# A change to a kernel

A Trainium2 kernel in raw Bass. Each change is traced through the code before it is run; then its result is given, and at the end why.

## The inputs

From the reference program:

~~~python
kernel_name = 'mk_adj_ffn_d2_adj_r2_713ed9'
~~~

The reference program's inputs, by name, type and shape:

~~~text
x: float32 [2048, 128]
adj: int32 [2048, 2048]
L0_gnn_W_gcn: float32 [127, 127]
L0_gnn_W_att: float32 [128, 128]
L0_gnn_a_att: float32 [256, 1]
L0_ffn_weight: float32 [128, 128]
L0_ffn_bias: float32 [128]
L1_gnn_W: float32 [128, 128]
L1_gnn_a: float32 [256, 1]
L1_ffn_Wq_pk: float32 [128, 1024]
L1_ffn_pk_keys: float32 [2, 128, 8, 64]
L1_ffn_Wq: float32 [128, 1024]
L1_ffn_keys_table: float32 [131072, 128]
L1_ffn_values_table: float32 [131072, 128]
L1_ffn_Wo: float32 [1024, 128]
~~~

## The kernel

This version passes the check below. Parts that the changes do not touch are left out, as marked.

~~~python
from contextlib import ExitStack
import concourse.bass as bass
from concourse import mybir
F32 = mybir.dt.float32
BF16 = mybir.dt.bfloat16
I32 = mybir.dt.int32
U32 = mybir.dt.uint32
ALU = mybir.AluOpType
ACT = mybir.ActivationFunctionType
X = mybir.AxisListType.X
P = 128
N = 2048
T = N // P
D = 128
G = 4
GT = T // G
GC = N // G
HEADS = 8
NKEY = 128
TOPK = 16
DK = D // 2
NKV = NKEY * NKEY
QSCALE = float(D) ** -0.5
LN_EPS = 1e-5
MASK_FILL = -9e15
CAUSAL_FILL = -1e30
LOWEST = -3.0e38
ARC_MIN = 1.0 + 1e-7
ARC_ROOT = 4.8828128e-4
NORM2_MIN = 1e-30
MIN_NORM = 1e-15
LNS_EPS = 1e-8
ALPHA = 0.2
RING = 4
QUARTERS = 4
QK = TOPK // QUARTERS
AHEAD = 4
ROW_SLOTS = (3, 6)
OUT_BANKS = ((0, 1, 5, 6), (1, 5, 6))
TURN_BANKS = (2, 3, 4)
GROUPS = [(0, 1), (1, 4), (4, 8), (8, 12), (12, 16)]
GROUP_AT = {13: 0, 23: 1, 43: 2, 58: 3}
QUERY_AT = {15: 0, 25: 1, 37: 2, 50: 3}
SIM_AT = {17: 0, 27: 1, 39: 2, 52: 3}
ELU_AT = {7: 0, 17: 1, 34: 2, 50: 3}
NORM_AT = {10: 0, 20: 1, 37: 2, 55: 3}
BEST_AT = {32: 0, 46: 1, 60: 2}
EARLY_ELU_AT = {28: 0, 44: 1, 60: 2}
WIDE_BANKS = (1, 2, 3, 0)
STAIRS = [(0, 1, 16), (1, 1, 8), (2, 2, 5), (4, 4, 3), (8, 8, 1)]
NCAND = sum(n * w for _, n, w in STAIRS)
class Count:
    def __init__(self):
        self.n = 0
    def one(self):
        self.n += 1
        return 1
def build(nc, x_d, adj_d, wg_d, watt_d, aatt_d, wffn_d, bffn_d, wgat_d, agat_d, wpkq_d, pkk_d, table_d, wo_d, out_d):
    with ExitStack() as ctx:
        def sb(name, shape, dt=F32):
            return ctx.enter_context(nc.sbuf_tensor(name, shape, dt))
        def sem(name):
            return ctx.enter_context(nc.semaphore(name))
        ps = ctx.enter_context(nc.psum_tensor("ps", [P, 8, 512], F32))
        xs = sb("xs", [P, T, D])
        aT = sb("aT", [P, N])
        work = sb("work", [P, 5 * N])
        ring = sb("ring", [P, RING, TOPK, 2 * D])
        staged = sb("staged", [P, 3, N], I32)
        prow = sb("prow", [P, 3, N])
# ... lines 71 to 83 left out
        def prow_of(layer, t):
            s = t % ROW_SLOTS[layer]
            return prow[:, s, :] if s < 3 else stagedf[:, s - 3, :]
        kv = work[:, 0:2 * N].rearrange("p (t c) -> p t c", t=T)
        kT = work[:, 2 * N:3 * N]
        prob = work[:, 3 * N:5 * N].rearrange("p (s n) -> p s n", s=2)
        ident = sb("ident", [P, P])
# ... lines 91 to 117 left out
        qpk = sb("qpk", [P, P])
        qT = sb("qT", [P, 8, P])
        sim = sb("sim", [P, 2, 2 * NKEY])
        simr = sb("simr", [P, 2, NKEY])
        pos = sb("pos", [P, 2, TOPK], U32)
        half = sb("half", [P, 2, 2, TOPK])
        cand = sb("cand", [P, 2, NCAND])
        candr = sb("candr", [P, NCAND])
        best = sb("best", [P, 2, TOPK])
        bpos = sb("bpos", [P, TOPK], U32)
        bposf = sb("bposf", [P, TOPK])
        pick = sb("pick", [P, TOPK, NCAND])
        rowf = sb("rowf", [P, TOPK])
        rows = sb("rows", [P, RING, TOPK], U32)
        nbest = sb("nbest", [P, 2])
        wexp = sb("wexp", [P, 2, TOPK])
        wsum = sb("wsum", [P, 2])
        wrec = sb("wrec", [P, 2])
        wgt = sb("wgt", [P, 4, TOPK])
        hoff = sb("hoff", [P, 1])
        acc = sb("acc", [P, 2, 2 * D])
        fin = sb("fin", [P, 4, D])
        acc_ps = ps[:, 0, 0:2 * D]
        iota_ps = ps[:, 0, 2 * D:2 * D + NCAND]
        cand_ps = ps[:, 0, 3 * D:3 * D + NCAND]
        nmax = sb("nmax", [P, 2])
        psum_row = sb("psum_row", [P, 4])
        prec = sb("prec", [P, 4])
        oT = sb("oT", [P, P])
        in_w, in_wg, in_fold, in_adj = sem("in_w"), sem("in_wg"), sem("in_fold"), [sem(f"in_adj{i}") for i in range(3)]
        in_x = [sem(f"in_x{i}") for i in range(G)]
        fold_full, fold_sb, norm_ok = sem("fold_full"), sem("fold_sb"), sem("norm_ok")
        u_full, u_copied, squares_ok, elu_ok = sem("u_full"), sem("u_copied"), sem("squares_ok"), sem("elu_ok")
        s_raw, s2c_ok, factor_ok, bias_ok = sem("s_raw"), sem("s2c_ok"), sem("factor_ok"), sem("bias_ok")
        abs_full, sig_ok = sem("abs_full"), sem("sig_ok")
        const_pool = sem("const_pool")
        wg_zero, const_ok, sign_ok = sem("wg_zero"), sem("const_ok"), sem("sign_ok")
        staged_free, dve_done = sem("staged_free"), sem("dve_done")
        to_act, from_act = sem("to_act"), sem("from_act")
        rows_ready, tr_full, tr_sb = sem("rows_ready"), sem("tr_full"), sem("tr_sb")
        prep_sb = sem("prep_sb")
        abs_ready, sgn_full, sgn_sb = sem("abs_ready"), sem("sgn_full"), sem("sgn_sb")
        t_ready, v_ready, lr_ready = sem("t_ready"), sem("v_ready"), sem("lr_ready")
        p_ready, p_used, pt_full, pt_sb = sem("p_ready"), sem("p_used"), sem("pt_full"), sem("pt_sb")
        hp_full, hp_free = sem("hp_full"), sem("hp_free")
        h_full, h_sb, s2_full, s2_sb = sem("h_full"), sem("h_sb"), sem("s2_full"), sem("s2_sb")
        bank7_free, act_ln = sem("bank7_free"), sem("act_ln")
        head_in, head_used, wo_in, wo_used = sem("head_in"), sem("head_used"), sem("wo_in"), sem("wo_used")
        qp_full, qp_sb, sim_full, sim_sb, sim_free = sem("qp_full"), sem("qp_sb"), sem("sim_full"), sem("sim_sb"), sem("sim_free")
        best_ready, wexp_ready, rows_full = sem("best_ready"), sem("wexp_ready"), sem("rows_full")
        gathered = [[sem(f"gathered{i}_{q}") for q in range(QUARTERS)] for i in range(RING)]
        slot_free = sem("slot_free")
        kv_full, kt_full, kt_sb = sem("kv_full"), sem("kt_full"), sem("kt_sb")
        s_full, nmax_full, prob_full = sem("s_full"), sem("nmax_full"), sem("prob_full")
        ot_full, ot_sb, proj_full, bank1_free = sem("ot_full"), sem("ot_sb"), sem("proj_full"), sem("bank1_free")
        out_ready, out_done = sem("out_ready"), sem("out_done")
        block = ctx.enter_context(nc.Block())
        @block.sync
        def _(sp):
            x_t = x_d.rearrange("(t p) d -> p t d", p=P)
            for g in range(G):
                sp.dma_start(xs[:, g * GT:(g + 1) * GT, :], x_t[:, g * GT:(g + 1) * GT, :]).then_inc(in_x[g], 16)
            sp.wait_ge(in_fold, 16 * 4)
            sp.wait_ge(in_w, 16 * 3)
            for t in range(T):
                if t >= 3:
                    sp.wait_ge(staged_free, t - 2)
                sp.dma_start(staged[:, t % 3, :], adj_d[t * P:(t + 1) * P, :]).then_inc(in_adj[t % 3], 16)
            def load_head(h):
                sp.dma_start(wpkq[:, :], wpkq_d[h]).then_inc(head_in, 16)
                sp.dma_start(keyd[0:DK, 0:NKEY], pkk_d[h, 0:DK, :]).then_inc(head_in, 16)
                sp.dma_start(keyd[DK:2 * DK, NKEY:2 * NKEY], pkk_d[h, DK:2 * DK, :]).then_inc(head_in, 16)
# ... lines 190 to 206 left out
        def _(pool):
# ... lines 208 to 216 left out
                                    base=0, pattern=[[-1, P]], channel_multiplier=1).then_inc(const_pool, 1)
            nc.gpsimd.iota(iota[:, :], pattern=[[1, NCAND]], base=0, channel_multiplier=0,
                           allow_small_or_imprecise_dtypes=True).then_inc(const_pool, 1)
            pool.wait_ge(const_pool, 7)
            pool.sem_inc(const_ok, 1)
            for g in range(G):
                pool.wait_ge(norm_ok, G + g + 1)
                part = xs[:, g * GT:(g + 1) * GT, :]
                nc.gpsimd.tensor_tensor(part, part, bffn[:, :].unsqueeze(1).to_broadcast([P, GT, D]), ALU.add).then_inc(bias_ok, 1)
            def gather(t):
                pool.wait_ge(rows_full, 1)
                pool.sem_inc(rows_full, -1)
                pool.wait_ge(slot_free, 1)
                pool.sem_inc(slot_free, -1)
                for k in range(TOPK):
                    nc.gpsimd.indirect_dma_start(
                        ring[:, t % RING, k, :], None, table_d,
                        bass.IndirectOffsetOnAxis(ap=rows[:, t % RING, k:k + 1], axis=0),
                    ).then_inc(gathered[t % RING][k // QK], 16)
            with pool.Fori(0, HEADS):
                for t in range(T):
                    gather(t)
        @block.vector
        def _(dve):
            v = nc.vector
            c = Count()
            S = [sc[:, i, :] for i in range(24)]
            def bc(a, w):
                return a.unsqueeze(2).to_broadcast([P, T, w])
            def ask():
                dve.wait_ge(from_act, 1)
                dve.sem_inc(from_act, -1)
            def moments(lo, hi):
                for t in range(lo, hi):
                    v.bn_stats(stats[:, t, :], xs[:, t, :]).then_inc(dve_done, c.one())
            def variance(lo, hi):
                dve.wait_ge(dve_done, c.n)
                for t in range(lo, hi):
                    v.bn_aggr(mv[:, t, :], stats[:, t, :]).then_inc(dve_done, c.one())
                dve.wait_ge(dve_done, c.n)
                v.tensor_scalar(S[0][:, lo:hi], mv[:, lo:hi, 1], LN_EPS, None, ALU.add).then_inc(to_act, 1)
            def inverse(lo, hi):
                var, tmp, r = S[0][:, lo:hi], S[1][:, lo:hi], S[2][:, lo:hi]
                ask()
                v.tensor_tensor(tmp, var, r, ALU.mult).then_inc(dve_done, c.one())
                dve.wait_ge(dve_done, c.n)
                v.tensor_tensor(tmp, tmp, r, ALU.mult).then_inc(dve_done, c.one())
                dve.wait_ge(dve_done, c.n)
                v.tensor_scalar(tmp, tmp, -0.5, 1.5, ALU.mult, ALU.add).then_inc(dve_done, c.one())
                dve.wait_ge(dve_done, c.n)
                v.tensor_tensor(r, r, tmp, ALU.mult).then_inc(dve_done, c.one())
                dve.wait_ge(dve_done, c.n)
            def normalize(lo, hi):
                for t in range(lo, hi):
                    ins = v.tensor_scalar(xn[:, t, :], xs[:, t, :], mv[:, t, 0:1], S[2][:, t:t + 1],
                                         ALU.subtract, ALU.mult)
                    if t % GT == GT - 1:
                        ins.then_inc(norm_ok, 1)
                    else:
                        ins.then_inc(dve_done, c.one())
            for h in range(2):
# ... lines 278 to 286 left out
            dve.wait_ge(norm_ok, G)
            v.tensor_scalar(S[5], xn[:, :, 0], ARC_MIN, None, ALU.max).then_inc(dve_done, c.one())
            dve.wait_ge(dve_done, c.n)
            v.tensor_scalar(S[6], S[5], 1.0, None, ALU.subtract).then_inc(dve_done, c.one())
            dve.wait_ge(dve_done, c.n)
            v.scalar_tensor_tensor(S[4], S[5], 1.0, S[6], ALU.add, ALU.mult).then_inc(dve_done, c.one())
            dve.wait_ge(in_w, 16 * 3)
            v.scalar_tensor_tensor(wabs[:, :], wffn[:, :], -1.0, wffn[:, :], ALU.mult, ALU.max).then_inc(dve_done, c.one())
            dve.wait_ge(dve_done, c.n)
            v.tensor_scalar(wabs[:, :], wabs[:, :], LNS_EPS, None, ALU.add).then_inc(prep_sb, 1)
            dve.wait_ge(squares_ok, G)
            v.tensor_scalar(S[3], S[3], NORM2_MIN, None, ALU.max).then_inc(to_act, 1)
            def tangent_squares(g):
                dve.wait_ge(u_full, g + 1)
                v.tensor_copy(s2b[:, g * GC:(g + 1) * GC], ps[:, g, :]).then_inc(u_copied, 1)
                dve.wait_ge(u_copied, g + 1)
                for i in range(GT):
                    t = g * GT + i
                    v.tensor_tensor_reduce(hB[:, t, 1:D], s2t[:, t, 1:D], s2t[:, t, 1:D], 1.0, 0.0,
                                           ALU.mult, ALU.add, S[10][:, t:t + 1]).then_inc(dve_done, c.one())
# ... lines 307 to 319 left out
            dve.wait_ge(dve_done, c.n)
            v.tensor_scalar(S[15], S[15], NORM2_MIN, None, ALU.max).then_inc(to_act, 1)
            dve.wait_ge(s_raw, 1)
            v.tensor_copy(sraw[:, :, :], ps[:, 0, 0:2 * T].rearrange("p (t k) -> p t k", t=T)).then_inc(dve_done, c.one())
# ... lines 324 to 331 left out
            v.tensor_tensor(S[12], S[11], S[11], ALU.mult).then_inc(to_act, 1)
            v.tensor_scalar(S[22], S[11], MIN_NORM, None, ALU.max).then_inc(dve_done, c.one())
            v.tensor_tensor(S[23], S[13], S[10], ALU.mult).then_inc(dve_done, c.one())
            dve.wait_ge(dve_done, c.n)
# ... lines 336 to 338 left out
            ask()
            v.tensor_scalar(S[6], S[1], ARC_MIN, None, ALU.max).then_inc(dve_done, c.one())
            dve.wait_ge(dve_done, c.n)
            v.scalar_tensor_tensor(S[7], S[11], ARC_ROOT, S[6], ALU.max, ALU.add).then_inc(to_act, 1)
# ... lines 343 to 345 left out
            def columns():
                for g in range(G):
                    dve.wait_ge(s2_full, 1)
                    dve.sem_inc(s2_full, -1)
                    v.tensor_copy(s2b[:, g * GC:(g + 1) * GC], ps[:, WIDE_BANKS[g], :]).then_inc(dve_done, c.one())
                dve.wait_ge(dve_done, c.n)
                dve.sem_inc(s2_sb, 1)
# ... lines 353 to 355 left out
            def masked(layer, t):
# ... lines 357 to 375 left out
                else:
# ... lines 377 to 380 left out
                    dve.wait_ge(dve_done, c.n)
                    v.tensor_scalar(nb[:, col], mm[:, col], -1.0, None, ALU.mult).then_inc(dve_done, c.one())
                    if t % RING == RING - 1:
                        dve.sem_inc(slot_free, 1)
            def leaky(t):
                dve.wait_ge(v_ready, 1)
                dve.sem_inc(v_ready, -1)
                row = prow_of(1, t)
                v.scalar_tensor_tensor(row, row, ALPHA, row, ALU.mult, ALU.max).then_inc(lr_ready, 1)
            def collect(layer, t):
                dve.wait_ge(hp_full, 1)
                dve.sem_inc(hp_full, -1)
                v.reciprocal(rinv[:, t:t + 1], rsum[:, t:t + 1]).then_inc(dve_done, c.one())
                dve.wait_ge(dve_done, c.n)
                v.tensor_scalar(u[:, t, :], ps[:, OUT_BANKS[layer][t % len(OUT_BANKS[layer])], 0:D], rinv[:, t:t + 1], None, ALU.mult).then_inc(dve_done, c.one())
                dve.wait_ge(dve_done, c.n)
                dve.sem_inc(hp_free, 1)
            def rows_done(layer):
                dve.wait_ge(p_used, ROW_SLOTS[layer])
                dve.sem_inc(p_used, -ROW_SLOTS[layer])
            def early_elu_in(g):
                cols = slice(g * GC, (g + 1) * GC)
                v.tensor_scalar(hT[:, cols], uf[:, cols], 0.0, None, ALU.min).then_inc(to_act, 1)
            def early_elu_out(g):
                cols = slice(g * GC, (g + 1) * GC)
                ask()
                v.scalar_tensor_tensor(uf[:, cols], hT[:, cols], -1.0, uf[:, cols], ALU.add, ALU.max).then_inc(elu_ok, 1)
# ... lines 408 to 424 left out
            def elu_in(g):
                lo, hi = GROUPS[g]
                v.tensor_scalar(fin[:, 0:hi - lo, :], u[:, lo:hi, :], 0.0, None, ALU.min).then_inc(to_act, 1)
            def elu_out(g):
                lo, hi = GROUPS[g]
# ... lines 430 to 440 left out
                dve.wait_ge(dve_done, c.n)
                v.tensor_scalar(S[0][:, lo:hi], mv[:, lo:hi, 1], LN_EPS, None, ALU.add).then_inc(to_act, 1)
            def normal(g):
                lo, hi = GROUPS[g]
# ... lines 445 to 462 left out
            dve.wait_ge(squares_ok, 2 * G + 2)
            v.tensor_scalar(S[4], S[3], 1.0, None, ALU.add).then_inc(dve_done, c.one())
            dve.wait_ge(dve_done, c.n)
            v.tensor_scalar(S[3], S[3], NORM2_MIN, None, ALU.max).then_inc(to_act, 1)
            ask()
            v.tensor_scalar(S[6], S[8], ARC_MIN, None, ALU.max).then_inc(dve_done, c.one())
            dve.wait_ge(dve_done, c.n)
            v.scalar_tensor_tensor(S[13], S[7], ARC_ROOT, S[6], ALU.max, ALU.add).then_inc(to_act, 1)
# ... lines 471 to 489 left out
            dve.wait_ge(squares_ok, 2 * G + 4)
            v.tensor_scalar(S[3], S[3], NORM2_MIN, None, ALU.max).then_inc(to_act, 1)
            ask()
            v.reciprocal(S[20], S[17]).then_inc(dve_done, c.one())
# ... lines 494 to 514 left out
            for g in range(G):
                cols = slice(g * GC, (g + 1) * GC)
                dve.wait_ge(abs_full, g + 1)
                v.tensor_scalar(hT[:, cols], hT[:, cols], LNS_EPS, None, ALU.add).then_inc(abs_ready, 1)
            for g in range(G):
                cols = slice(g * GC, (g + 1) * GC)
# ... lines 521 to 538 left out
            def settle():
                dve.wait_ge(dve_done, c.n)
            def find_start(t):
                s = t % 2
                dve.wait_ge(sim_sb, 1)
                dve.sem_inc(sim_sb, -1)
                dve.sem_inc(sim_free, 1)
                v.max(half[:, 0, 0, 0:8], sim[:, s, 0:NKEY])
                v.max(half[:, 1, 0, 0:8], sim[:, s, NKEY:2 * NKEY]).then_inc(dve_done, c.one())
            def find_replace(t):
                s = t % 2
                for p in range(2):
                    one = sim[:, s, p * NKEY:(p + 1) * NKEY]
                    v.match_replace(simr[:, p, :], half[:, p, 0, 0:8], one, LOWEST)
                    v.max_index(pos[:, p, 0:8], half[:, p, 0, 0:8], one)
            def find_second(t):
                for p in range(2):
                    v.max(half[:, p, 0, 8:16], simr[:, p, :])
            def find_index(t):
                for p in range(2):
                    v.max_index(pos[:, p, 8:16], half[:, p, 0, 8:16], simr[:, p, :])
            def find_rows(t):
                v.tensor_copy(half[:, 0, 1, :], pos[:, 0, :])
                v.tensor_scalar(half[:, 1, 1, :], pos[:, 1, :], float(NKEY), hoff[:, 0:1], ALU.mult, ALU.add)
            def find_pairs(t):
                at = 0
                for i0, n, w in STAIRS:
                    out = cand[:, :, at:at + n * w].rearrange("p c (i j) -> p c i j", i=n)
                    first = half[:, 0, :, i0:i0 + n].unsqueeze(3).to_broadcast([P, 2, n, w])
                    second = half[:, 1, :, 0:w].unsqueeze(2).to_broadcast([P, 2, n, w])
                    v.tensor_tensor(out, first, second, ALU.add)
                    at += n * w
            def find_best(t):
                v.tensor_copy(cand_ps, cand[:, 1, :])
                v.max(best[:, t % 2, 0:8], cand[:, 0, :])
            def find_best_replace(t):
                v.match_replace(candr[:, :], best[:, t % 2, 0:8], cand[:, 0, :], LOWEST)
                v.max_index(bpos[:, 0:8], best[:, t % 2, 0:8], cand[:, 0, :])
                v.tensor_scalar(nbest[:, t % 2:t % 2 + 1], best[:, t % 2, 0:1], -1.0, None, ALU.mult)
            def find_best_second(t):
                v.max(best[:, t % 2, 8:16], candr[:, :]).then_inc(best_ready, 1)
            def find_best_index(t):
                v.tensor_copy(bposf[:, 0:8], bpos[:, 0:8])
                v.max_index(bpos[:, 8:16], best[:, t % 2, 8:16], candr[:, :]).then_inc(dve_done, c.one())
            def look_up_1(t):
                v.tensor_copy(bposf[:, 8:16], bpos[:, 8:16]).then_inc(dve_done, c.one())
            def look_up_2(t):
                v.tensor_tensor(pick[:, :, :], bposf[:, :].unsqueeze(2).to_broadcast([P, TOPK, NCAND]),
                                iota_ps.unsqueeze(1).to_broadcast([P, TOPK, NCAND]), ALU.is_equal).then_inc(dve_done, c.one())
            def look_up_3(t):
                v.tensor_tensor(pick[:, :, :], pick[:, :, :],
                                cand_ps.unsqueeze(1).to_broadcast([P, TOPK, NCAND]), ALU.mult).then_inc(dve_done, c.one())
            def look_up_4(t):
                v.tensor_reduce(rowf[:, :], pick[:, :, :], X, ALU.add).then_inc(dve_done, c.one())
            def look_up_5(t):
                v.tensor_copy(rows[:, t % RING, :], rowf[:, :]).then_inc(rows_full, 1)
            def weigh_1(t):
                dve.wait_ge(wexp_ready, 1)
                dve.sem_inc(wexp_ready, -1)
                v.reciprocal(wrec[:, t % 2:t % 2 + 1], wsum[:, t % 2:t % 2 + 1])
            def weigh_2(t):
                v.tensor_scalar(wgt[:, t % 4, :], wexp[:, t % 2, :], wrec[:, t % 2:t % 2 + 1], None, ALU.mult)
            def sum_rows(t, k):
                row, w = ring[:, t % RING, k, :], wgt[:, t % 4, k:k + 1]
                if k == 0:
                    return v.tensor_scalar(acc_ps, row, w, None, ALU.mult)
                out = acc_ps if k < TOPK - 1 else kv[:, t, :] if t > 0 else acc[:, 0, :]
                return v.scalar_tensor_tensor(out, row, w, acc_ps, ALU.mult, ALU.add)
            def score_max(t):
                dve.wait_ge(s_full, 1)
                dve.sem_inc(s_full, -1)
                v.reduce_max(nmax[:, t % 2:t % 2 + 1],
                             ps[:, 4:8, :].rearrange("p b n -> p (b n)")[:, 0:(t + 1) * P], X,
                             negate=True).then_inc(nmax_full, 1)
            def add_out_1(t):
                dve.wait_ge(proj_full, 1)
                dve.sem_inc(proj_full, -1)
                v.reciprocal(prec[:, t % 4:t % 4 + 1], psum_row[:, t % 4:t % 4 + 1])
            def add_out_2(t):
                if t == T - 1:
                    dve.sem_inc(wo_used, 1)
                v.scalar_tensor_tensor(xs[:, t, :], ps[:, 1, P:2 * P], prec[:, t % 4:t % 4 + 1], xs[:, t, :],
                                       ALU.mult, ALU.add).then_inc(bank1_free, 1)
            def landed(h, t, q):
                dve.wait_ge(gathered[t % RING][q], h * (16 * QK * (T // RING)) + 16 * QK * (t // RING + 1))
            def sum_even(t, k):
                sum_rows(t, k).then_inc(dve_done, c.one())
            def sum_odd(t, k):
                settle()
                sum_rows(t, k).then_inc(dve_done, c.one())
                settle()
            def find_halves(t):
                find_start(t)
                if t == 0:
                    v.tensor_copy(iota_ps, iota[:, :])
                settle()
                for f in (find_replace, find_second, find_index):
                    f(t)
                    v.drain()
            def find_all(t):
                for f in (find_rows, find_pairs, find_best, find_best_replace, find_best_second):
                    f(t)
                    v.drain()
                for f in (find_best_index, look_up_1, look_up_2, look_up_3, look_up_4):
                    f(t)
                    settle()
                look_up_5(t)
            def step(h, t, first, last):
                a = (t + AHEAD) % T
                find = not (last and t >= T - AHEAD)
                prev = not (first and t == 0)
                out = not (first and t < 2)
                weigh = not (last and t >= T - AHEAD + 1)
                if t == T - AHEAD and find:
                    v.tensor_scalar(hoff[:, :], hoff[:, :], float(NKV), None, ALU.add)
                if find:
                    find_start(a)
                settle()
                if last and t == T - 1:
                    score_max(t - 1)
                landed(h, t, 0)
                sum_even(t, 0)
# ... lines 661 to 670 left out
                if find:
                    find_second(a)
                if prev and (t - 1) % T < 8:
                    score_max((t - 1) % T)
                sum_odd(t, 3)
                landed(h, t, 1)
                sum_even(t, 4)
                if find:
                    find_index(a)
                if prev and (t - 1) % T >= 8 and not (last and t == T - 1):
                    score_max((t - 1) % T)
                sum_odd(t, 5)
                sum_even(t, 6)
# ... lines 684 to 689 left out
                sum_even(t, 8)
                if find:
                    find_pairs(a)
                if weigh:
                    weigh_2((t + AHEAD - 1) % T)
                sum_odd(t, 9)
                sum_even(t, 10)
                if find:
                    find_best(a)
                sum_odd(t, 11)
                landed(h, t, 3)
                sum_even(t, 12)
                if find:
                    find_best_replace(a)
                sum_odd(t, 13)
                sum_even(t, 14)
                if find:
                    find_best_second(a)
                settle()
                if t == 0:
                    sum_rows(t, TOPK - 1).then_inc(dve_done, c.one())
                    settle()
                else:
                    sum_rows(t, TOPK - 1).then_inc(kv_full, 1)
                    v.drain()
                dve.sem_inc(slot_free, 1)
                if find:
                    find_best_index(a)
                    settle()
                    look_up_1(a)
                    settle()
                    look_up_2(a)
                    settle()
                    look_up_3(a)
                    settle()
                    look_up_4(a)
                    settle()
                    look_up_5(a)
                if last and t == T - 1:
                    settle()
                    dve.sem_inc(out_ready, 1)
            def weigh(t):
                weigh_1(t)
                v.drain()
                weigh_2(t)
            dve.sem_inc(sim_free, 1)
# ... lines 736 to 790 left out
            elu_out(4)
            normal(4)
            settle()
            dve.sem_inc(dve_done, -c.n)
            c.n = 0
            for t in range(T):
                step(0, t, True, False)
            settle()
            dve.sem_inc(dve_done, -c.n)
            c.n = 0
            with dve.Fori(1, HEADS - 1) as h:
                for t in range(T):
                    step(h, t, False, False)
                settle()
                dve.sem_inc(dve_done, -c.n)
                c.n = 0
            for t in range(T):
                step(HEADS - 1, t, False, True)
            score_max(T - 1)
            add_out_1(T - 2)
            v.drain()
            add_out_2(T - 2)
            add_out_1(T - 1)
            v.drain()
            v.scalar_tensor_tensor(xs[:, T - 1, :], ps[:, 1, P:2 * P], prec[:, 3:4], xs[:, T - 1, :],
                                   ALU.mult, ALU.add).then_inc(out_ready, 1)
        @block.scalar
        def _(act):
            s = nc.scalar
            S = [sc[:, i, :] for i in range(24)]
            act.wait_ge(wg_zero, 1)
            act.dma_start(wcat[1:D, 1:D], wg_d).then_inc(in_wg, 16)
            act.dma_start(watt[:, :], watt_d).then_inc(in_fold, 16)
            act.dma_start(wgat[:, :], wgat_d).then_inc(in_fold, 16)
            act.dma_start(avec[:, 0, :], aatt_d).then_inc(in_fold, 16)
            act.dma_start(avec[:, 1, :], agat_d).then_inc(in_fold, 16)
            act.dma_start(wffn[:, :], wffn_d).then_inc(in_w, 16)
            act.dma_start(bffn[0:64, :], bffn_d.partition_broadcast(64)).then_inc(in_w, 16)
            act.dma_start(bffn[64:P, :], bffn_d.partition_broadcast(64)).then_inc(in_w, 16)
            def answer(out, in_, func, scale=1.0):
                act.wait_ge(to_act, 1)
                act.sem_inc(to_act, -1)
                s.activation(out, in_, func, scale=scale).then_inc(from_act, 1)
            def turned(reader):
                for g in range(G):
                    act.wait_ge(tr_full, 1)
                    act.sem_inc(tr_full, -1)
                    s.activation(aT[:, g * GC:(g + 1) * GC], ps[:, g, :], ACT.Copy).then_inc(reader, 1)
            def after_ln(out, ln, scale):
                act.wait_ge(act_ln, 1)
                act.sem_inc(act_ln, -1)
                return s.activation(out, ln, ACT.Exp, scale=scale)
            def root(out, ln, in_, bias=0.0):
                act.wait_ge(to_act, 1)
                act.sem_inc(to_act, -1)
                s.activation(ln, in_, ACT.Ln, bias=bias).then_inc(act_ln, 1)
                after_ln(out, ln, 0.5).then_inc(from_act, 1)
            def norm_root(lo, hi):
                act.wait_ge(to_act, 1)
                act.sem_inc(to_act, -1)
                s.activation(S[1][:, lo:hi], S[0][:, lo:hi], ACT.Ln).then_inc(act_ln, 1)
                after_ln(S[2][:, lo:hi], S[1][:, lo:hi], -0.5).then_inc(from_act, 1)
            def norm_roots():
                for h in range(2):
                    norm_root(h * T // 2, (h + 1) * T // 2)
            def sinh_parts(x):
                act.wait_ge(to_act, 1)
                act.sem_inc(to_act, -1)
                s.activation(S[16], x, ACT.Ln).then_inc(act_ln, 1)
                after_ln(S[17], S[16], 0.5).then_inc(act_ln, 1)
                act.wait_ge(act_ln, 1)
                act.sem_inc(act_ln, -1)
                s.activation(S[18], S[17], ACT.Exp)
                s.activation(S[19], S[17], ACT.Exp, scale=-1.0).then_inc(from_act, 1)
            def turned(g):
                act.wait_ge(tr_full, 1)
                act.sem_inc(tr_full, -1)
                s.activation(aT[:, g * GC:(g + 1) * GC], ps[:, g, :], ACT.Copy).then_inc(tr_sb, 1)
            def squares(g, of, out, to):
                for i in range(GT):
                    t = g * GT + i
                    ins = s.activation(to[:, t, 1:D], of(t), ACT.Square, accum_out=out[:, t:t + 1])
                ins.then_inc(squares_ok, 1)
# ... lines 874 to 908 left out
            def attend(layer):
                def turned_probs(n):
                    act.wait_ge(pt_full, 1)
                    act.sem_inc(pt_full, -1)
                    s.activation(ptg[:, n % 3, :], ps[:, TURN_BANKS[n % 3], :], ACT.Copy).then_inc(pt_sb, 1)
                def add_s1(t):
                    act.wait_ge(t_ready, 1)
                    act.sem_inc(t_ready, -1)
                    row = prow_of(1, t)
                    s.activation(row, row, ACT.Identity, bias=s1[:, t:t + 1]).then_inc(v_ready, 1)
                def probs(t):
                    row = prow_of(layer, t)
                    if layer == 0:
                        act.wait_ge(t_ready, 1)
                        act.sem_inc(t_ready, -1)
                    else:
                        act.wait_ge(lr_ready, 1)
                        act.sem_inc(lr_ready, -1)
                    s.activation(row, row, ACT.Exp, bias=nb[:, t:t + 1],
                                 accum_out=rsum[:, t:t + 1]).then_inc(p_ready, 1)
# ... lines 929 to 952 left out
                for t in range(T):
# ... lines 954 to 960 left out
                    beside(4 * t + 2)
                    if layer == 1 and t + 4 < T:
                        add_s1(t + 4)
                    turned_probs(4 * t + 3)
                    beside(4 * t + 3)
            def elu_exp(g):
                lo, hi = GROUPS[g]
                answer(fin[:, 0:hi - lo, :], fin[:, 0:hi - lo, :], ACT.Exp)
            def early_exp(g):
                cols = slice(g * GC, (g + 1) * GC)
                answer(hT[:, cols], hT[:, cols], ACT.Exp)
            def group_out(g):
                lo, hi = GROUPS[g]
                act.wait_ge(tr_full, 1)
                act.sem_inc(tr_full, -1)
                s.activation(aT[:, lo * P:hi * P], ps[:, 7, 0:(hi - lo) * P], ACT.Copy).then_inc(bank7_free, 1)
            def query_out():
                act.wait_ge(qp_full, 1)
                act.sem_inc(qp_full, -1)
                s.activation(qpk[:, :], ps[:, 7, 0:P], ACT.Copy).then_inc(qp_sb, 1)
            def sim_out(t):
                act.wait_ge(sim_full, 1)
                act.sem_inc(sim_full, -1)
                s.activation(sim[:, t % 2, :], ps[:, 7, 2 * P:4 * P], ACT.Copy).then_inc(sim_sb, 1)
                s.activation(qT[:, t % 8, :], ps[:, 7, P:2 * P], ACT.Copy, scale=QSCALE).then_inc(bank7_free, 1)
            def exp_best(t):
                act.wait_ge(best_ready, 1)
                act.sem_inc(best_ready, -1)
                s.activation(wexp[:, t % 2, :], best[:, t % 2, :], ACT.Exp, bias=nbest[:, t % 2:t % 2 + 1],
                             accum_out=wsum[:, t % 2:t % 2 + 1]).then_inc(wexp_ready, 1)
# ... lines 991 to 1030 left out
            query_out()
            sim_out(AHEAD)
            def project_out(t):
                act.wait_ge(qp_full, 1)
                act.sem_inc(qp_full, -1)
                s.activation(qpk[:, :], ps[:, 2, 0:P], ACT.Copy)
                s.activation(qT[:, t % 8, :], ps[:, 2, P:2 * P], ACT.Copy, scale=QSCALE).then_inc(qp_sb, 1)
                act.wait_ge(sim_full, 1)
                act.sem_inc(sim_full, -1)
                if t == T - 1:
                    act.sem_inc(head_used, 1)
                s.activation(sim[:, t % 2, :], ps[:, 3, 0:2 * P], ACT.Copy).then_inc(sim_sb, 1)
            def softmax(t):
                act.wait_ge(nmax_full, 1)
                act.sem_inc(nmax_full, -1)
                L = (t + 1) * P
                s.activation(prob[:, t % 2, 0:L], ps[:, 4:8, :].rearrange("p b n -> p (b n)")[:, 0:L], ACT.Exp,
                             bias=nmax[:, t % 2:t % 2 + 1], accum_out=psum_row[:, t % 4:t % 4 + 1]).then_inc(prob_full, 1)
            def turned_out(t, parity):
                for b in range(t // 4 + 1):
                    n = min(4, t + 1 - 4 * b)
                    act.wait_ge(pt_full, 1)
                    act.sem_inc(pt_full, -1)
                    s.activation(pts[:, (parity + b) % 2, 0:n * P], ps[:, 2 + (parity + b) % 2, 0:n * P],
                                 ACT.Copy).then_inc(pt_sb, 1)
                act.wait_ge(ot_full, 1)
                act.sem_inc(ot_full, -1)
                s.activation(oT[:, :], ps[:, 1, 0:P], ACT.Copy).then_inc(ot_sb, 1)
            def key_out(t):
                act.wait_ge(kt_full, 1)
                act.sem_inc(kt_full, -1)
                s.activation(kT[:, t * P:(t + 1) * P], ps[:, 2, 0:P], ACT.Copy).then_inc(kt_sb, 1)
            def step(t, first, last):
                if not (last and t >= T - AHEAD + 1):
                    exp_best((t + AHEAD - 1) % T)
                if not (last and t >= T - AHEAD - 1):
                    project_out((t + AHEAD + 1) % T)
                if t == 1:
                    key_out(0)
                if last and t == T - 1:
                    softmax(t - 1)
                    key_out(t)
                    turned_out(t - 1, PARITY[t - 1])
                    return
                if not (first and t == 0):
                    softmax((t - 1) % T)
                    turned_out((t - 1) % T, PARITY[(t - 1) % T])
                if t > 0:
                    key_out(t)
            for t in range(T):
                step(t, True, False)
            with act.Fori(1, HEADS - 1):
                for t in range(T):
                    step(t, False, False)
            for t in range(T):
                step(t, False, True)
            softmax(T - 1)
            turned_out(T - 1, PARITY[T - 1])
        @block.tensor
        def _(pe):
            m = nc.tensor
            def turn(g, passes):
                pe.wait_ge(norm_ok, passes * G + g + 1)
                for i in range(GT):
                    ins = m.transpose(ps[:, g, i * P:(i + 1) * P], xn[:, g * GT + i, :], ident[:, :])
                ins.then_inc(tr_full, 1)
# ... lines 1097 to 1100 left out
            pe.wait_ge(fold_sb, 1)
            m.matmul(ps[:, 5, 0:P], fold[:, 0, :], watt[:, :], start=True, stop=True)
            m.matmul(ps[:, 5, P:2 * P], watt[:, :], fold[:, 0, :], start=True, stop=True)
            m.transpose(ps[:, 5, 2 * P:3 * P], wgat[:, :], ident[:, :]).then_inc(fold_full, 1)
            def tangent(g):
                pe.wait_ge(tr_sb, 1)
                pe.sem_inc(tr_sb, -1)
                for i in range(GT):
                    t = g * GT + i
                    ins = m.matmul(ps[:, g, i * P:(i + 1) * P], aT[:, t * P:(t + 1) * P], wg, start=True, stop=True)
                ins.then_inc(u_full, 1)
            turn(0, 0)
            pe.wait_ge(fold_sb, 2)
            for layer in range(2):
                ins = m.matmul(ps[:, 6, 2 * layer:2 * layer + 2], fold[:, 1 + layer, :], avec[:, layer, :], start=True, stop=True)
            ins.then_inc(fold_full, 1)
            for g in range(1, G):
# ... lines 1118 to 1121 left out
            for t in range(T):
                ins = m.matmul(ps[:, 4 + t // GT, t % GT * P:(t % GT + 1) * P], aT[:, t * P:(t + 1) * P], wga, start=True, stop=True)
            ins.then_inc(h_full, 1)
            pe.wait_ge(u_copied, 1)
            for t in range(T):
                ins = m.matmul(ps[:, 0, 2 * t:2 * t + 2], aT[:, t * P:(t + 1) * P], w12[:, 0, :], start=True, stop=True)
            ins.then_inc(s_raw, 1)
            def widen(g):
                for i in range(GT):
                    t = g * GT + i
                    ins = m.matmul(ps[:, WIDE_BANKS[g], i * P:(i + 1) * P], s2c[:, t:t + 1].to_broadcast([P, P]), ident[:, :],
                                   start=True, stop=True)
                ins.then_inc(s2_full, 1)
            def operands_ready():
                pe.wait_ge(h_sb, G)
                pe.sem_inc(h_sb, -G)
                pe.wait_ge(s2_sb, 1)
                pe.sem_inc(s2_sb, -1)
# ... lines 1140 to 1143 left out
            def attend(layer):
                blocks = [(t, b) for t in range(T) for b in range(T // 4)]
                banks = len(OUT_BANKS[layer])
                def turn_probs(n):
                    t, b = blocks[n]
                    if b == 0:
                        pe.wait_ge(p_ready, 1)
                        pe.sem_inc(p_ready, -1)
                    row = prow_of(layer, t)
                    for i in range(4):
                        j = 4 * b + i
                        ins = m.transpose(ps[:, TURN_BANKS[n % 3], i * P:(i + 1) * P], row[:, j * P:(j + 1) * P], ident[:, :])
                    ins.then_inc(pt_full, 1)
                def sum_probs(n):
                    t, b = blocks[n]
                    if b == 0 and t >= banks:
                        pe.wait_ge(hp_free, 1)
                        pe.sem_inc(hp_free, -1)
# ... lines 1162 to 1186 left out
            def group(g):
                lo, hi = GROUPS[g]
                pe.wait_ge(rows_ready, 1)
                pe.sem_inc(rows_ready, -1)
                if g > 0:
                    pe.wait_ge(bank7_free, 1)
                    pe.sem_inc(bank7_free, -1)
                for i in range(hi - lo):
                    ins = m.transpose(ps[:, 7, i * P:(i + 1) * P], fin[:, i, :], ident[:, :])
                ins.then_inc(tr_full, 1)
            def query(t):
                if t == 0:
                    pe.wait_ge(head_in, 48)
                    pe.sem_inc(head_in, -48)
                pe.wait_ge(bank7_free, 1)
                pe.sem_inc(bank7_free, -1)
                pe.wait_ge(sim_free, 1)
                pe.sem_inc(sim_free, -1)
                cols = aT[:, t * P:(t + 1) * P]
                m.matmul(ps[:, 7, 0:P], wpkq[:, 0:D], cols, start=True, stop=True)
                m.matmul(ps[:, 7, P:2 * P], wpkq[:, D:2 * D], cols, start=True, stop=True).then_inc(qp_full, 1)
            def similar():
                pe.wait_ge(qp_sb, 1)
                pe.sem_inc(qp_sb, -1)
                m.matmul(ps[:, 7, 2 * P:4 * P], qpk[:, :], keyd[:, :], start=True, stop=True).then_inc(sim_full, 1)
            attend(0)
            for g in range(G):
# ... lines 1214 to 1216 left out
            for g in range(G):
                pe.wait_ge(abs_ready, 1)
                pe.sem_inc(abs_ready, -1)
                for i in range(GT):
                    t = g * GT + i
                    ins = m.matmul(ps[:, 4 + g, i * P:(i + 1) * P], sgT[:, t * P:(t + 1) * P], wsgn[:, :],
                                   start=True, stop=True)
                for i in range(GT):
                    t = g * GT + i
                    ins = m.matmul(ps[:, g, i * P:(i + 1) * P], hT[:, t * P:(t + 1) * P], wabs[:, :], start=True, stop=True)
                ins.then_inc(sgn_full, 1)
            for g in range(G):
                turn(g, 2)
            for g in range(G):
                pe.wait_ge(tr_sb, 1)
                pe.sem_inc(tr_sb, -1)
                for i in range(GT):
                    t = g * GT + i
                    ins = m.matmul(ps[:, 7, 2 * t:2 * t + 2], aT[:, t * P:(t + 1) * P], w12[:, 1, :], start=True, stop=True)
            ins.then_inc(s_raw, 1)
            def rows_out(g):
                for i in range(GT):
                    t = g * GT + i
                    ins = m.matmul(ps[:, 4 + g, i * P:(i + 1) * P], aT[:, t * P:(t + 1) * P], wgat[:, :], start=True, stop=True)
                ins.then_inc(h_full, 1)
            rows_out(0)
# ... lines 1243 to 1254 left out
            def project(t):
                if t == 0:
                    pe.wait_ge(head_in, 48)
                    pe.sem_inc(head_in, -48)
                pe.wait_ge(sim_free, 1)
                pe.sem_inc(sim_free, -1)
                cols = aT[:, t * P:(t + 1) * P]
                m.matmul(ps[:, 2, 0:P], wpkq[:, 0:D], cols, start=True, stop=True)
                m.matmul(ps[:, 2, P:2 * P], wpkq[:, D:2 * D], cols, start=True, stop=True).then_inc(qp_full, 1)
                pe.wait_ge(qp_sb, 1)
                pe.sem_inc(qp_sb, -1)
                m.matmul(ps[:, 3, 0:2 * P], qpk[:, :], keyd[:, :], start=True, stop=True).then_inc(sim_full, 1)
            def turn_keys(t):
                pe.wait_ge(kv_full, 1)
                pe.sem_inc(kv_full, -1)
                m.transpose(ps[:, 2, 0:P], kv[:, t, 0:D], ident[:, :]).then_inc(kt_full, 1)
            def scores(t):
                pe.wait_ge(kt_sb, 1)
                pe.sem_inc(kt_sb, -1)
                for at in range(0, t * P, 512):
                    w = min(512, t * P - at)
                    m.matmul(ps[:, 4 + at // 512, 0:w], qT[:, t % 8, :], kT[:, at:at + w], start=True, stop=True)
                own = ps[:, 4 + t // 4, t * P % 512:t * P % 512 + P]
                m.matmul(own, ident[:, :], causal[:, :], start=True, stop=False)
                m.matmul(own, qT[:, t % 8, :], kT[:, t * P:(t + 1) * P], start=False, stop=True).then_inc(s_full, 1)
            def exponentials():
                pe.wait_ge(prob_full, 1)
                pe.sem_inc(prob_full, -1)
            def values(t, parity):
                last = t // 4
                def turn_probs(b):
                    for j in range(4 * b, min(4 * b + 4, t + 1)):
                        ins = m.transpose(ps[:, 2 + (parity + b) % 2, j % 4 * P:(j % 4 + 1) * P],
                                          prob[:, t % 2, j * P:(j + 1) * P], ident[:, :])
                    ins.then_inc(pt_full, 1)
                turn_probs(0)
                pe.wait_ge(bank1_free, 1)
                pe.sem_inc(bank1_free, -1)
                for b in range(last + 1):
                    if b < last:
                        turn_probs(b + 1)
                    pe.wait_ge(pt_sb, 1)
                    pe.sem_inc(pt_sb, -1)
                    for j in range(4 * b, min(4 * b + 4, t + 1)):
                        ins = m.matmul(ps[:, 1, 0:P], kv[:, j, D:2 * D], pts[:, (parity + b) % 2, j % 4 * P:(j % 4 + 1) * P],
                                       start=(j == 0), stop=(j == t))
                ins.then_inc(ot_full, 1)
                if t == 0:
                    pe.wait_ge(wo_in, 16)
                    pe.sem_inc(wo_in, -16)
                pe.wait_ge(ot_sb, 1)
                pe.sem_inc(ot_sb, -1)
                m.matmul(ps[:, 1, P:2 * P], oT[:, :], wo[:, :], start=True, stop=True).then_inc(proj_full, 1)
            def step(t, first, last):
                if not (last and t >= T - AHEAD - 1):
                    project((t + AHEAD + 1) % T)
                if t == 1:
                    turn_keys(0)
                    scores(0)
                if not (first and t == 0):
                    exponentials()
                if last and t == T - 1:
                    turn_keys(t)
                    scores(t)
                    values(t - 1, PARITY[t - 1])
                    return
                if not (first and t == 0):
                    values((t - 1) % T, PARITY[(t - 1) % T])
                if t > 0:
                    turn_keys(t)
                    scores(t)
            for t in range(T):
                step(t, True, False)
            with pe.Fori(1, HEADS - 1):
                for t in range(T):
                    step(t, False, False)
            for t in range(T):
                step(t, False, True)
            exponentials()
            values(T - 1, PARITY[T - 1])
PARITY = [sum(s // 4 + 1 for s in range(t)) % 2 for t in range(T)]
def kernel(x, adj, L0_gnn_W_gcn, L0_gnn_W_att, L0_gnn_a_att, L0_ffn_weight, L0_ffn_bias, L1_gnn_W, L1_gnn_a,
           L1_ffn_Wq_pk, L1_ffn_pk_keys, L1_ffn_Wq, L1_ffn_keys_table, L1_ffn_values_table, L1_ffn_Wo):
# ... lines 1338 to 1359 left out
    args = [nc.dram_tensor(n, a.shape, mybir.dt.from_np(a.dtype), kind="ExternalInput").ap() for n, a in arrays.items()]
    args.append(nc.dram_tensor("out", (N, D), F32, kind="ExternalOutput").ap())
    build(nc, *args)
    r = run_bass_kernel_spmd(nc, [arrays], core_ids=[0])
    return r.results[0]["out"]
~~~

## The check

Each version is built for the chip and then run in the instruction-level simulator with its race detector on. The run must end, and the outputs must be finite and agree with the reference within bounds. A version can fail by a data race, a semaphore race, a deadlock, NaN or inf, wrong values, a read of memory that it has not written, or a refusal by the build. The simulator fills memory that was never written with NaN and refuses most reads of bytes that still belong to an earlier tile. The race detector takes semaphore waits and drains, with what follows from them, as order. Queue order serves between TensorE's matmuls and transposes, except in the row-tile case below; on another engine it does not order a compute instruction's write after an earlier compute instruction's read, whatever the distance. It also counts as data races, when nothing orders them, two engines on one PSUM bank and 32-partition quadrant, reads included; two matmuls from different row tiles of one tiling mode into one bank and quadrant; and two Pool instructions in which different Q7 cores both read or both write the same 16 partitions, the cores being counted from each operand's start partition. A wait on an engine's compute instruction covers its earlier compute instructions. Most reads of SBUF or PSUM bytes last written under another tensor's name are refused, padding included.

## Change 1, to the kernel above

~~~diff
--- before.py
+++ after.py
@@ -141,6 +141,7 @@
         iota_ps = ps[:, 0, 2 * D:2 * D + NCAND]
         cand_ps = ps[:, 0, 3 * D:3 * D + NCAND]
         nmax = sb("nmax", [P, 2])
+        npart = sb("npart", [P, 2])
         psum_row = sb("psum_row", [P, 4])
         prec = sb("prec", [P, 4])
         oT = sb("oT", [P, P])
@@ -166,7 +167,7 @@
         qp_full, qp_sb, sim_full, sim_sb, sim_free = sem("qp_full"), sem("qp_sb"), sem("sim_full"), sem("sim_sb"), sem("sim_free")
         best_ready, wexp_ready, rows_full = sem("best_ready"), sem("wexp_ready"), sem("rows_full")
         gathered = [[sem(f"gathered{i}_{q}") for q in range(QUARTERS)] for i in range(RING)]
-        slot_free = sem("slot_free")
+        slot_free, last_in = sem("slot_free"), sem("last_in")
         kv_full, kt_full, kt_sb = sem("kv_full"), sem("kt_full"), sem("kt_sb")
         s_full, nmax_full, prob_full = sem("s_full"), sem("nmax_full"), sem("prob_full")
         ot_full, ot_sb, proj_full, bank1_free = sem("ot_full"), sem("ot_sb"), sem("proj_full"), sem("bank1_free")
@@ -232,7 +233,7 @@
                     nc.gpsimd.indirect_dma_start(
                         ring[:, t % RING, k, :], None, table_d,
                         bass.IndirectOffsetOnAxis(ap=rows[:, t % RING, k:k + 1], axis=0),
-                    ).then_inc(gathered[t % RING][k // QK], 16)
+                    ).then_inc(last_in if t == T - 1 and k == TOPK - 1 else gathered[t % RING][k // QK], 16)
             with pool.Fori(0, HEADS):
                 for t in range(T):
                     gather(t)
@@ -620,7 +621,8 @@
                 v.scalar_tensor_tensor(xs[:, t, :], ps[:, 1, P:2 * P], prec[:, t % 4:t % 4 + 1], xs[:, t, :],
                                        ALU.mult, ALU.add).then_inc(bank1_free, 1)
             def landed(h, t, q):
-                dve.wait_ge(gathered[t % RING][q], h * (16 * QK * (T // RING)) + 16 * QK * (t // RING + 1))
+                per = [16 * (QK - (q == QUARTERS - 1 and s == T - 1)) for s in range(t % RING, T, RING)]
+                dve.wait_ge(gathered[t % RING][q], h * sum(per) + sum(per[:t // RING + 1]))
             def sum_even(t, k):
                 sum_rows(t, k).then_inc(dve_done, c.one())
             def sum_odd(t, k):
@@ -705,6 +707,8 @@
                 sum_even(t, 14)
                 if find:
                     find_best_second(a)
+                if t == T - 1:
+                    dve.wait_ge(last_in, h * 16 + 16)
                 settle()
                 if t == 0:
                     sum_rows(t, TOPK - 1).then_inc(dve_done, c.one())
@@ -806,7 +810,14 @@
                 c.n = 0
             for t in range(T):
                 step(HEADS - 1, t, False, True)
-            score_max(T - 1)
+            dve.wait_ge(s_full, 1)
+            dve.sem_inc(s_full, -1)
+            v.reduce_max(npart[:, 0:1], ps[:, 4:8, :].rearrange("p b n -> p (b n)")[:, 0:(T - 1) * P], X, negate=True)
+            dve.wait_ge(s_full, 1)
+            dve.sem_inc(s_full, -1)
+            v.reduce_max(npart[:, 1:2], ps[:, 7, 3 * P:4 * P], X, negate=True)
+            v.drain()
+            v.tensor_tensor(nmax[:, 1:2], npart[:, 0:1], npart[:, 1:2], ALU.min).then_inc(nmax_full, 1)
             add_out_1(T - 2)
             v.drain()
             add_out_2(T - 2)
@@ -1046,8 +1057,10 @@
                 L = (t + 1) * P
                 s.activation(prob[:, t % 2, 0:L], ps[:, 4:8, :].rearrange("p b n -> p (b n)")[:, 0:L], ACT.Exp,
                              bias=nmax[:, t % 2:t % 2 + 1], accum_out=psum_row[:, t % 4:t % 4 + 1]).then_inc(prob_full, 1)
-            def turned_out(t, parity):
+            def turned_out(t, parity, key=None):
                 for b in range(t // 4 + 1):
+                    if key and b == 2:
+                        key_out(key)
                     n = min(4, t + 1 - 4 * b)
                     act.wait_ge(pt_full, 1)
                     act.sem_inc(pt_full, -1)
@@ -1069,8 +1082,7 @@
                     key_out(0)
                 if last and t == T - 1:
                     softmax(t - 1)
-                    key_out(t)
-                    turned_out(t - 1, PARITY[t - 1])
+                    turned_out(t - 1, PARITY[t - 1], t)
                     return
                 if not (first and t == 0):
                     softmax((t - 1) % T)
@@ -1271,16 +1283,21 @@
             def scores(t):
                 pe.wait_ge(kt_sb, 1)
                 pe.sem_inc(kt_sb, -1)
+                past_scores(t)
+                own_scores(t)
+            def past_scores(t):
                 for at in range(0, t * P, 512):
                     w = min(512, t * P - at)
-                    m.matmul(ps[:, 4 + at // 512, 0:w], qT[:, t % 8, :], kT[:, at:at + w], start=True, stop=True)
+                    ins = m.matmul(ps[:, 4 + at // 512, 0:w], qT[:, t % 8, :], kT[:, at:at + w], start=True, stop=True)
+                return ins if t else None
+            def own_scores(t):
                 own = ps[:, 4 + t // 4, t * P % 512:t * P % 512 + P]
                 m.matmul(own, ident[:, :], causal[:, :], start=True, stop=False)
                 m.matmul(own, qT[:, t % 8, :], kT[:, t * P:(t + 1) * P], start=False, stop=True).then_inc(s_full, 1)
             def exponentials():
                 pe.wait_ge(prob_full, 1)
                 pe.sem_inc(prob_full, -1)
-            def values(t, parity):
+            def values(t, parity, key=None):
                 last = t // 4
                 def turn_probs(b):
                     for j in range(4 * b, min(4 * b + 4, t + 1)):
@@ -1291,13 +1308,19 @@
                 pe.wait_ge(bank1_free, 1)
                 pe.sem_inc(bank1_free, -1)
                 for b in range(last + 1):
-                    if b < last:
+                    if b < last and not (key and b == 1):
                         turn_probs(b + 1)
                     pe.wait_ge(pt_sb, 1)
                     pe.sem_inc(pt_sb, -1)
                     for j in range(4 * b, min(4 * b + 4, t + 1)):
                         ins = m.matmul(ps[:, 1, 0:P], kv[:, j, D:2 * D], pts[:, (parity + b) % 2, j % 4 * P:(j % 4 + 1) * P],
                                        start=(j == 0), stop=(j == t))
+                    if key and b == 1:
+                        turn_keys(key)
+                        pe.wait_ge(kt_sb, 1)
+                        pe.sem_inc(kt_sb, -1)
+                        own_scores(key)
+                        turn_probs(b + 1)
                 ins.then_inc(ot_full, 1)
                 if t == 0:
                     pe.wait_ge(wo_in, 16)
@@ -1314,9 +1337,8 @@
                 if not (first and t == 0):
                     exponentials()
                 if last and t == T - 1:
-                    turn_keys(t)
-                    scores(t)
-                    values(t - 1, PARITY[t - 1])
+                    past_scores(t).then_inc(s_full, 1)
+                    values(t - 1, PARITY[t - 1], t)
                     return
                 if not (first and t == 0):
                     values((t - 1) % T, PARITY[(t - 1) % T])
~~~

### Trace

1. Hunks in order.
- `npart`, a new SBUF tensor `[P, 2]`, 8 bytes per partition.
- New semaphore `last_in`.
- `gather`: the last row (t=15, k=15) of each head increments `last_in` instead of `gathered[3][3]`.
- `landed`: per-slot counts are recomputed for the missing 16.
- `step` (DVE): at t=15, a wait on `last_in` before the k=15 sum.
- DVE tail: `score_max(T - 1)` becomes two `reduce_max` (columns 0:1920 of banks 4 to 7, then bank 7 columns 384:512), two `s_full` waits, a drain and a `min` into `nmax[:, 1:2]`.
- ACT: `turned_out` gains `key`, with `key_out(15)` between b=1 and b=2 of tile 14.
- PE: `scores` splits into `past_scores` and `own_scores`; `values` gains `key`, placing `turn_keys(15)` and `own_scores(15)` after b=1 of tile 14; the last step runs `past_scores(15)` with an `s_full` increment first.

2. Gather counts. For residue 3 and q=3, s runs over 3, 7, 11, 15, so `per` = [64, 64, 64, 48], with sum 240 per head. Head 0, t=15 waits for 240, which is all of k=12..14 at t=15 plus the earlier tiles. Head 7, t=3 waits for 1680+64 = 1744. Other q and residues give 64 each, 256 per head, as before (16*4*4). Can an increment from a later tile meet one of these waits early? Slot 3 is refilled only after `slot_free`, which DVE issues after the k=15 sum, so the counts match.

3. `last_in`: one 16 per head. DVE waits `h * 16 + 16`: 16 for head 0, 128 for head 7. The Trainium skill on DMA says the full 16 is what means landed. The wait stands before `settle()` and before `sum_rows(t, TOPK - 1)`, the only reader of ring row k=15. The next head's t=15 gather follows later `slot_free` increments, so two such DMAs are not in flight together.

4. PE in the last step, t=15. `project` is skipped (15 >= 11). `exponentials()` waits `prob_full` of softmax(14), so ACT has finished reading banks 4 to 7. DVE's `score_max(14)` preceded that through `nmax_full`. `past_scores(15)` then runs `at` = 0, 512, 1024, 1536, with widths 512, 512, 512 and 384, into banks 4, 5, 6 and bank 7 columns 0:384. It reads kT 0:1920, whose last part was awaited by `scores(14)`. The last of the four matmuls increments `s_full`; matmuls complete in order, so it stands for all four. The write side here is ordered.

5. `values(14, PARITY[14], 15)`. PARITY[14] = (4+8+12+8) % 2 = 0, so blocks 0, 1, 2, 3 use banks 2, 3, 2, 3. PE issues turn 0 (bank 2), turn 1 (bank 3), `pt_sb`, sums, `pt_sb`, sums, then `turn_keys(15)` into bank 2, `kt_sb`, `own_scores(15)`, turn 2 (bank 2), and at b=2 turn 3 (bank 3). Is bank 2 free for the key transpose? ACT's copy of block 0 was awaited by the b=0 `pt_sb`. Is it free for turn 2? The `kt_sb` wait covers ACT's key read.

6. ACT side of the same tile: pt 0, pt 1, then at b=2 `key_out(15)` waits `kt_full`, copies bank 2 to kT and increments `kt_sb`; then pt 2, pt 3, `ot_full`. This interleaving equals PE's. `turn_keys` needs `kv_full` of tile 15, which DVE issues in its step 15 before the changed tail. The printed part has no cycle: nothing DVE needs before that sum appears to come from `own_scores(15)`. Lines 661 to 670 and 684 to 689 of `step` are left out and are not guessed at.

7. `s_full` now rises twice from PE with no DVE handshake between. Could the first DVE wait be met by the wrong increment? Both come from one engine in program order, so the value 1 always means the past scores; the second wait, after a decrement, needs the second increment. The waits count properly. They do not, however, hold the second increment's matmuls back until the first reduce has finished.

8. That opens a question on bank 7. DVE: `v.reduce_max(npart[:, 0:1], ps[:, 4:8, :].rearrange("p b n -> p (b n)")[:, 0:(T - 1) * P], X, negate=True)` covers 15*128 = 1920 columns: banks 4, 5, 6 (1536) plus bank 7 columns 0:384. PE: `own = ps[:, 4 + t // 4, t * P % 512:t * P % 512 + P]` with t=15 is bank 7, columns 384:512. The bytes are disjoint, but the bank and all four quadrants are shared. The Trainium skill on PSUM says a different address in the same bank and quadrant still collides, and the check counts any two engines there.

9. Is anything ordering that reduce before `own_scores(15)`? PE's waits ahead of it are `prob_full` (softmax 14), `bank1_free` (an earlier output add), `pt_sb` twice, `kv_full` and `kt_sb`. `kv_full` comes from DVE's k=15 sum of step 15, which stands before the reduce in DVE's stream. `kt_sb` comes from ACT's `key_out(15)`, which waits only on `kt_full` from PE. The later bank releases, `add_out_2(14)` and on, follow the tail's reduces. No increment follows the first reduce until `nmax_full`, which PE meets only through softmax(15). In the other direction, the first reduce waits only for the first `s_full`, already raised by `past_scores`. So neither access is ordered before the other.

10. Would they also overlap in time? After `kv_full`, DVE goes through a drain and a settle to the reduce, 1920 elements at 1 per cycle, about 2 µs. PE meanwhile needs one transpose, one small ACT copy and then two matmuls into bank 7, which can easily fall within that read, whose last fifth is in bank 7. The missing order does not depend on that timing. In the former code one `s_full` followed all score matmuls, so the reduce could not begin before bank 7 was complete; the split removed that protection.

11. Remaining places. `own_scores` with `start=True` clears written bits of bank 7, not data, so columns 0:384 keep their scores, and the following `start=False` adds onto the mask. The `min` of two negated maxima is the negated maximum; `npart` is written in both columns before the drain and read after it; `nmax[:, 1:2]` is tile 15's slot. The second reduce follows the second `s_full`. Both reduces take a single PSUM input on VectorE, which is legal. Values would be right if timing were kind.

12. Weighing: counts, key order and arithmetic close. The fault is the DVE read of bank 7 in the first tail reduce against PE's `own_scores(15)` writes to bank 7 with no semaphore between them. It is present on every schedule as an unordered pair. The forecast is a data race by PSUM bank conflict.

Verdict before the run: it fails with a data race (chance of passing: 4 in 100).

### Result

The version failed with a data race.

~~~text
PsumBankConflict: PSUM bank conflict (core 0): PE WRITE(ps) and the earlier DVE READ(ps) both use PSUM bank 7, partitions 0-31, and nothing orders them: the earlier instruction is DVE instruction #7170 and engine PE is only synchronized with DVE instructions through #7169.
Prior Instruction I-6447 : DVE TensorReduce out=[dt.float32@npart_set:[[2, 128], [1, 1]]] in=[dt.float32@ps_set+2048:[[4096, 128], [1, 1920]]] op=AluOpType.max axis=AxisListType.X negate=True 
Current Instruction I-12431 :  PE Matmult out=[dt.float32@ps_set+3968:[[4096, 128], [1, 128]]] in=[dt.float32@causal_set:[[128, 128], [1, 128]], dt.float32@ident_set:[[128, 128], [1, 128]]] start_tensor_calc=True stop_tensor_calc=False tile_size=(128, 128) tile_position=(0, 0) 
~~~

## Trying a fix

Steps 8 and 9 found this. The DVE TensorReduce, `ps_set+2048` with 1920 columns, is the first tail reduce; the PE Matmult at `ps_set+3968` is the causal-mask product of `own_scores(15)`. Both use bank 7. The first reduce must keep out of that bank.

~~~diff
--- before.py
+++ after.py
@@ -813,8 +813,8 @@
             dve.wait_ge(s_full, 1)
             dve.sem_inc(s_full, -1)
-            v.reduce_max(npart[:, 0:1], ps[:, 4:8, :].rearrange("p b n -> p (b n)")[:, 0:(T - 1) * P], X, negate=True)
+            v.reduce_max(npart[:, 0:1], ps[:, 4:7, :].rearrange("p b n -> p (b n)"), X, negate=True)
             dve.wait_ge(s_full, 1)
             dve.sem_inc(s_full, -1)
-            v.reduce_max(npart[:, 1:2], ps[:, 7, 3 * P:4 * P], X, negate=True)
+            v.reduce_max(npart[:, 1:2], ps[:, 7, :], X, negate=True)
             v.drain()
             v.tensor_tensor(nmax[:, 1:2], npart[:, 0:1], npart[:, 1:2], ALU.min).then_inc(nmax_full, 1)
~~~

The first reduce now reads 1536 columns in banks 4 to 6, which PE no longer writes; the second reads all 512 columns of bank 7 after the second `s_full`. Together they still cover 2048 scores, and no semaphore count changes, so no wait cycle is added. The remaining risk is a fault hidden in the rest of the tail, such as the moved key copy, whose printed waits appear to close. Chance of passing: 93 in 100.

The patched version passed the check.

The pass bears out that keeping the first reduce off bank 7 removes the conflict; the patched version was not run on a chip. The patch cures the fault. It gives up the early reduction of bank 7's columns 0:384, now read after the second `s_full`. "The first reduce must keep out of that bank" is too strong: a semaphore wait by PE before `own_scores(15)`, raised by that reduce, would also order the pair.

## Why change 1 failed

The rule is in the Trainium skill's PSUM page and in the check: two engines on one bank and 32-partition quadrant must be ordered, whatever the columns. In the starting kernel the one `s_full` of tile 15 followed all its score matmuls, so no reduce could start before them. On a chip, overlapping accesses raise `PSUM_COLLISION` and mostly return wrong data to the reader, per the PSUM page; how often these two would overlap was not measured.

The trace in hindsight. Steps 8 and 9 decided it, and both hold. Recounted: 240 per head and 1744 for slot 3, PARITY[14] = 32 % 2 = 0, and 384 of 1920 as a fifth all hold. Step 7's "no DVE handshake between" is false as worded: PE waits for `bank1_free` and `kv_full`, both from DVE, between the two increments, as step 9 lists. Neither is raised after the first reduce, so the conclusion stands. Step 10's overlap in time is an estimate, not run. Step 6 rested partly on left-out lines of `step`; the patched version keeps the gather counts, `last_in` and the moved key, so in the simulator those doubts close.

To carry over. When one semaphore increment is split so that a reader may start on part of a PSUM result, compare the early read with the still-pending writes by bank and quadrant, not by column.
